# A change to a kernel

A Trainium2 kernel in raw Bass. Each change is traced through the code before it is run; then its result is given, and at the end why.

## The inputs

From the reference program:

~~~python
kernel_name = 'mk_xattn_ffn_d1_seqx_r2_861f9f'
~~~

The reference program's inputs, by name, type and shape:

~~~text
x: float32 [2, 2048, 512]
ctx_1024: float32 [2, 77, 512]
L0_xattn_Wq: float32 [512, 512]
L0_xattn_bq: float32 [512]
L0_xattn_Wk: float32 [512, 512]
L0_xattn_bk: float32 [512]
L0_xattn_Wv: float32 [512, 512]
L0_xattn_bv: float32 [512]
L0_xattn_Wo: float32 [512, 512]
L0_xattn_bo: float32 [512]
L0_ffn_w_gate: float32 [1408, 512]
L0_ffn_w_up: float32 [1408, 512]
L0_ffn_w_down: float32 [512, 1408]
~~~

## The kernel

This version passes the check below. Parts that the changes do not touch are left out, as marked.

~~~python
from collections import namedtuple
from contextlib import ExitStack
import numpy as np
import concourse.bass as bass
from concourse import mybir
F32 = mybir.dt.float32
F32R = mybir.dt.float32r
BF16 = mybir.dt.bfloat16
I16 = mybir.dt.int16
ACT = mybir.ActivationFunctionType
ALU = mybir.AluOpType
AX = mybir.AxisListType
P = 128
B, SEQ, E = 2, 2048, 512
CTX = 77
HEADS, HD = 16, 32
FF = 1408
EC = E // P
FC = FF // P
T = B * SEQ // P
TB = SEQ // P
SCALE = float(HD) ** -0.5
LN_EPS = 1e-5
MASKED = -1.0e30
S_BANKS = 3
S_HEADS = 6
S_PARTS = [(0, 0, 4), (1, 4, 6), (1, 6, 8), (2, 8, 12), (3, 12, 16)]
HALF_HEADS = HEADS // 2
HALF_ROWS = HALF_HEADS * CTX
PV_CHUNKS = -(-HALF_ROWS // P)
VW = HD + 1
def pv_chunk(k):
    lo, hi = k * P, min((k + 1) * P, HALF_ROWS)
    return hi - lo, lo // CTX, (hi - 1) // CTX
PLACED = sum(pv_chunk(k)[2] - pv_chunk(k)[1] + 1 for k in range(PV_CHUNKS))
PV_HEADS = max(pv_chunk(k)[2] - pv_chunk(k)[1] + 1 for k in range(PV_CHUNKS))
BLK = 16
QMAX = 6.0
TINY = 1e-12
TIES_DOWN = 1.0 - 2.0 ** -23
EXP_MASK = 0x7F80
HALF_BIT = 0x0040
ULP_SHIFT = 2.0 ** 22
ULP_FLOOR = 1.5 * ULP_SHIFT
RING = 5
GU_N = 352
GU = FF // GU_N
HQ_GROUPS = [(0, 4), (4, 8), (8, FC)]
SC = FC + EC
SB = SC * P // BLK
def valid(t):
    return not isinstance(t, int) or 0 <= t < T
def reached(value):
    return not isinstance(value, int) or value > 0
def bcast(ap, n):
    return ap.unsqueeze(2).to_broadcast([ap.shape[0], ap.shape[1], n])
def blocks(ap):
    return ap.rearrange("p (b k) -> p b k", k=BLK)
class Part:
    def __init__(self, lo=None, hi=None):
        self.cols = slice(lo, hi)
        self.blocks = slice(lo and lo // BLK, hi and hi // BLK)
ALL = Part()
class Quant:
    def __init__(self, ctx, nc, name, n):
        nb = n // BLK
        sb = lambda s, shape, dt=F32: ctx.enter_context(nc.sbuf_tensor(f"{name}_{s}", shape, dt))
        sem = lambda s: ctx.enter_context(nc.semaphore(f"{name}_{s}"))
# ... lines 69 to 75 left out
    def block_max(self, v, src, part=ALL):
        v.tensor_reduce(self.amax[:, part.blocks], blocks(src[:, part.cols]), AX.X, ALU.max,
                        apply_absolute_value=True).then_inc(self.amax_ready, 1)
    def block_scale(self, v, done, factor=1.0 / QMAX, part=ALL):
        v.wait_ge(self.amax_ready, done)
        v.tensor_scalar(self.scale[:, part.blocks], self.amax[:, part.blocks], factor, TINY,
                        ALU.mult, ALU.max).then_inc(self.scale_ready, 1)
    def invert(self, v, done, part=ALL):
        v.wait_ge(self.scale_ready, done)
        v.reciprocal(self.inv[:, part.blocks], self.scale[:, part.blocks]).then_inc(self.inv_ready, 1)
    def negate(self, v, done, factor=1.0, part=ALL):
        v.wait_ge(self.inv_ready, done)
        v.tensor_scalar(self.ninv[:, part.blocks], self.inv[:, part.blocks], factor, -TIES_DOWN,
                        ALU.mult, ALU.mult).then_inc(self.ninv_ready, 1)
    def divide(self, v, done, src, part=ALL):
        v.wait_ge(self.ninv_ready, done)
        v.tensor_tensor(blocks(self.z[:, part.cols]), blocks(src[:, part.cols]), bcast(self.ninv[:, part.blocks], BLK),
                        ALU.mult).then_inc(self.z_ready, 1)
    def shift(self, s, done, part=ALL):
        s.wait_ge(self.z_ready, done)
        s.activation(self.magic[:, part.cols], self.z[:, part.cols], ACT.Copy, scale=ULP_SHIFT).then_inc(self.shifted_ready, 1)
    def make_magic(self, v, done, part=ALL):
        v.wait_ge(self.shifted_ready, done)
        magic = self.magic[:, part.cols].bitcast(I16)
        v.tensor_scalar(magic, magic, EXP_MASK, HALF_BIT, ALU.bitwise_and, ALU.bitwise_or).then_inc(self.magic_ready, 1)
    def add_magic(self, v, done, part=ALL):
        v.wait_ge(self.magic_ready, done)
        v.scalar_tensor_tensor(out=self.z[:, part.cols], in0=self.magic[:, part.cols], scalar=ULP_FLOOR,
                               in1=self.z[:, part.cols], op0=ALU.max, op1=ALU.add).then_inc(self.sum_ready, 1)
    def take_magic(self, v, done, part=ALL):
# ... lines 106 to 108 left out
    def rescale(self, v, done, out, part=ALL):
        v.wait_ge(self.grid_ready, done)
        return v.tensor_tensor(blocks(out[:, part.cols]), blocks(self.z[:, part.cols]),
                               bcast(self.scale[:, part.blocks], BLK), ALU.mult)
# ... lines 113 to 120 left out
ROW = 2 * FF
KEPT = 3 * P
ROOM = ROW - KEPT
class Setup:
    def __init__(self, nc):
        with ExitStack() as sctx:
            def row(*tiles):
                sctx.enter_context(nc.sbuf_tensor(f"kept_{tiles[0][0]}", [P, KEPT], F32))
                made = [sctx.enter_context(nc.sbuf_tensor(name, shape, F32)) for name, shape in tiles]
                used = sum(int(np.prod(shape[1:])) for _, shape in tiles)
                sctx.enter_context(nc.sbuf_tensor(f"left_{tiles[0][0]}", [P, ROOM - used], F32))
                return made
# ... lines 133 to 136 left out
class Shared:
    def __init__(self, ctx, nc):
        sb = lambda name, shape, dt=F32: ctx.enter_context(nc.sbuf_tensor(name, shape, dt))
# ... lines 140 to 149 left out
        self.xn_ps = ctx.enter_context(nc.psum_tensor("xn_ps", [P, 512], F32))
        self.x1_stored, self.wd_stored = ctx.enter_context(nc.semaphore("x1_stored")), ctx.enter_context(nc.semaphore("wd_stored"))
GU_PIECES = 2 * FC
PIECES = GU_PIECES + FC
class FfnInput:
    def __init__(self, ctx, nc, k):
        sb = lambda name, shape: ctx.enter_context(nc.sbuf_tensor(name, shape, F32))
        sem = lambda name: ctx.enter_context(nc.semaphore(name))
# ... lines 158 to 166 left out
    def x1(self, t):
        return self.k.xin[:, (t + T) % RING, :]
    def load(self, sp, t, src):
        if reached(t):
            sp.wait_ge(self.x1_loaded, 16 * t)
        sp.dma_start(self.x1(t), src).then_inc(self.x1_loaded, 16)
# ... lines 173 to 188 left out
    def centre(self, act, t):
        act.wait_ge(self.nmean_ready, t + 1)
        act.wait_ge(self.x1_loaded, 16 * (t + 1))
        if reached(t):
            act.wait_ge(self.quant.z_ready, PIECES + t)
        act.activation(self.k.xn[:], self.x1(t), ACT.Identity, bias=self.nmean[:, 0:1], scale=1.0).then_inc(self.xc_ready, 1)
    def block_max(self, dve, t):
        dve.wait_ge(self.xc_ready, t + 1)
        self.quant.block_max(dve, self.k.xn[:])
    def invert(self, dve, t):
        dve.wait_ge(self.rstd_q_ready, t + 1)
        self.quant.block_scale(dve, PIECES + t + 1, factor=self.rstd_q[:, 0:1])
        self.quant.invert(dve, PIECES + t + 1)
    def divide(self, dve, t):
        self.quant.negate(dve, PIECES + t + 1, factor=self.rstd[:, 0:1])
        self.quant.divide(dve, PIECES + t + 1, self.k.xn[:])
# ... lines 205 to 212 left out
    def transpose(self, pe, t):
        pe.wait_ge(self.xq_ready, t + 1)
        if reached(t):
            pe.wait_ge(self.xql_ready, t)
        for c in range(EC):
            last = pe.transpose(self.k.xn_ps[:, c * P:(c + 1) * P], self.k.w_q[:, c * P:(c + 1) * P], self.k.ident[:])
        last.then_inc(self.xqT_done, 1)
    def high(self, act, t):
        act.wait_ge(self.xqT_done, t + 1)
        act.activation(self.k.xnh[:].rearrange("p c k -> p (c k)"), self.k.xn_ps[:], ACT.Copy).then_inc(self.xqh_ready, 1)
# ... lines 223 to 228 left out
def attention(nc, keep, k, f, x, ctx_in, Wq, bq, Wk, bk, Wv, bv, Wo, bo, w_gate, w_up, w_down, x1_dram, wd_dram):
    with ExitStack() as ctx:
        sb = lambda name, shape, dt=F32: ctx.enter_context(nc.sbuf_tensor(name, shape, dt))
        ps = lambda name, shape: ctx.enter_context(nc.psum_tensor(name, shape, F32))
        sem = lambda name: keep.enter_context(nc.semaphore(name))
        TP = 3
# ... lines 235 to 253 left out
        with ExitStack() as sctx:
            sps = lambda name, shape, dt=F32: sctx.enter_context(nc.psum_tensor(name, shape, dt))
# ... lines 256 to 297 left out
        LAST = T + 1
        LOOPS = [(4, TB), (TB + 1, GU_PIECES - 2), (GU_PIECES, T - 2)]
        def run(eng, iteration, a):
            for lo, hi in LOOPS + [(LAST + 1, LAST + 1)]:
                for one in range(a, lo):
                    iteration(one, one + 2)
                if lo < hi:
                    with eng.Fori(lo, hi) as i:
                        iteration(i, i + 2, down=(lo >= GU_PIECES))
                a = hi
        def piece(n):
            return not isinstance(n, int) or 0 <= n < PIECES
        def first_input(a, *tiles):
            return isinstance(a, int) and a - T + 1 in (tiles or (0, 1))
        def sp_part(sp):
            def load(t):
                if reached(t):
                    sp.wait_ge(x_loaded, 16 * t)
                sp.dma_start(xin[:, t % RING, :], x_t[t]).then_inc(x_loaded, 16)
            def store(t):
                sp.wait_ge(x1_ready, t + 1)
                if reached(t):
                    sp.wait_ge(x1_stored, 16 * t)
                sp.dma_start(x1_t[t], x1[:, t % 2, :]).then_inc(x1_stored, 16)
            def load_piece(n):
# ... lines 323 to 326 left out
                if n < GU_PIECES:
                    src = (w_gate, w_up)[n // FC].rearrange("(f p) d -> f p d", p=P)[n % FC]
                    dst = w_in[:, n % 2, :]
                else:
# ... lines 331 to 334 left out
            def store_piece(n):
# ... lines 336 to 338 left out
                if c >= 1:
                    sp.wait_ge(wd_stored, 16 * c)
                sp.dma_start(wd_dram[:, :, c, :], wd_out[:, c % 2].bitcast(F32)).then_inc(wd_stored, 16)
            def load_weight(i, w):
                sp.dma_start(w_nat[i][:], w.rearrange("(c p) d -> p c d", p=P)).then_inc(w_loaded[i], 16)
# ... lines 344 to 382 left out
        def pool_part(pool):
            def row_scale(t):
                pool.wait_ge(mv_ready, t + 1)
                if reached(t):
                    pool.wait_ge(rstd_ready, t)
                pool.tensor_tensor(veps[:], mv[:, 1:2], k.eps[:], ALU.add).then_inc(veps_ready, 1)
                pool.wait_ge(veps_ready, t + 1)
                pool.tensor_tensor(rstd[:], veps[:], k.half_neg[:], ALU.pow).then_inc(rstd_ready, 1)
            def add_bias(t):
                pool.wait_ge(xn_ready, t + 1)
                pool.tensor_tensor(xin[:, t % RING, :], xin[:, t % RING, :], bo_all[:], ALU.add).then_inc(xb_ready, 1)
            def divide_piece(n):
                wquant.divide(pool, n + 1, w_in[:, n % 2, :])
            def rescale_piece(n):
                if reached(n):
                    pool.wait_ge(wT_done, n)
                wquant.rescale(pool, n + 1, w_q[:]).then_inc(wq_ready, 1)
            def iteration(a, n, down=None):
                if piece(n):
                    divide_piece(n)
                    rescale_piece(n)
                if valid(a + 2):
                    row_scale(a + 2)
                    add_bias(a + 2)
            pool.memset(ident[:], 0.0).then_inc(ident_zero, 1)
            pool.memset(mask[:], 0.0).then_inc(ident_zero, 1)
            pool.wait_ge(ident_zero, 2)
            pool.affine_select(out=ident[:], in_=ident[:], compare_op=ALU.not_equal, fill=1.0, base=0,
                               pattern=[[-1, P]], channel_multiplier=1).then_inc(ident_ready, 1)
            pool.affine_select(out=mask[:], in_=mask[:], compare_op=ALU.is_ge, fill=MASKED, base=0,
                               pattern=[[-1, CTX]], channel_multiplier=1).then_inc(const_ready, 1)
            pool.memset(k.half_neg[:], -0.5).then_inc(const_ready, 1)
            pool.memset(k.eps[:], LN_EPS).then_inc(pool_consts, 1)
            pool.memset(k.minus_one[:], -1.0).then_inc(pool_consts, 1)
            pool.memset(k.over_qmax[:], 1.0 / QMAX).then_inc(pool_consts, 1)
            pool.memset(vext[:, :, :, :, HD:VW], 1.0).then_inc(const_ready, 1)
            pool.memset(kbd[:], 0.0).then_inc(zeroed, 1)
            pool.memset(vbd[:], 0.0).then_inc(zeroed, 1)
            pool.wait_ge(const_ready, 3)
            pool.wait_ge(pool_consts, 3)
            row_scale(0)
            row_scale(1)
            divide_piece(0)
            rescale_piece(0)
            divide_piece(1)
            pool.wait_ge(rows_loaded, 16)
            add_bias(0)
            rescale_piece(1)
            row_scale(2)
            divide_piece(2)
            add_bias(1)
            add_bias(2)
            rescale_piece(2)
            run(pool, iteration, 1)
            for t in range(3):
                f.scalars(pool, t)
        def pe_part(pe, first_gate, first_up):
            def lows_of(n):
                return max(0, min(n - EC, EC)) + max(0, n - 3 * EC)
            def weight_transposed(i):
                for d in range(EC):
                    n = i * EC + d
                    pe.wait_ge(w_loaded[4 if i == 0 and d >= EC // 2 else i], 16)
                    if n >= TP:
                        pe.wait_ge(wth_ready, n - TP + 1)
                        if reached(lows_of(n - TP + 1)):
                            pe.wait_ge(wtl_ready, lows_of(n - TP + 1))
                    if i == 3 and n % TP < 2:
                        pe.wait_ge(v_ready, n % TP + 1)
                    for c in range(EC):
# ... lines 453 to 492 left out
            def transpose_piece(n):
                pe.wait_ge(wq_ready, n + 1)
                if isinstance(n, int):
                    pe.wait_ge(xnl_ready, (1, 2, 2)[n] if n < 3 else min(n, T))
                    if n == 2:
# ... lines 498 to 519 left out
            def transpose_xn(t):
                pe.wait_ge(xn_ready, t + 1)
                if not isinstance(t, int) or t >= 2:
                    pe.wait_ge(wl_ready, t + 1 if not isinstance(t, int) else min(t + 1, PIECES))
                elif t == 1:
                    pe.wait_ge(wl_ready, 1)
# ... lines 526 to 533 left out
            def scores(a):
                pe.wait_ge(q_ready, a + 1)
                if reached(a):
                    pe.wait_ge(pT_ready, S_BANKS * a)
                if not reached(a):
                    pe.wait_ge(kbd_ready, 1)
                b = a // TB
                causal = isinstance(a, int) and a % TB == 0
                for i, (c, h0, h1) in enumerate(S_PARTS):
                    bank, o = h0 // S_HEADS, (h0 % S_HEADS) * CTX
# ... lines 544 to 547 left out
                    last = pe.matmul(out, qt[:, c, :], kbd[:, b, c, (h0 % 4) * CTX:(h0 % 4 + h1 - h0) * CTX],
                                     start=not causal, stop=True)
                    if i in (1, 3, 4):
                        last.then_inc(s_done, 1)
            def probs_v(t):
# ... lines 553 to 555 left out
                b = t // TB
                if not reached(t):
                    pe.wait_ge(v_placed[0], 16 * PLACED)
                    pe.wait_ge(wth_ready, 4 * EC)
                    pe.wait_ge(wtl_ready, 2 * EC)
                elif isinstance(t, int) and t == 1:
                    pe.wait_ge(v_placed[1], 16 * PLACED)
                for half in range(2):
# ... lines 564 to 570 left out
            def iteration(a, n, down=None):
                if valid(a):
                    project_q(a)
                if isinstance(a, int) and a == 1:
                    transpose_piece(2)
                if valid(a - 2):
                    transpose_att(a - 2)
                if valid(a - 1):
                    transpose_probs(a - 1)
                if valid(a):
                    transpose_q(a)
                if valid(a + 1):
                    transpose_xn(a + 1)
                if isinstance(a, int) and a == T:
                    first_gate(pe, 0)
                if isinstance(a, int) and a == T + 1:
                    first_gate(pe, 1)
                if valid(a - 2):
                    project_out(a - 2)
                if valid(a):
                    scores(a)
                if valid(a - 1):
                    probs_v(a - 1)
                if isinstance(a, int) and a == T:
                    first_up(pe)
                if piece(n):
                    transpose_piece(n)
                if first_input(a, 0):
                    pe.wait_ge(wl_ready, PIECES)
                    f.transpose(pe, 0)
# ... lines 601 to 617 left out
        def act_part(act):
# ... lines 619 to 628 left out
            def piece_high(n, down):
                act.wait_ge(wT_done, n + 1)
                if down:
                    c = n - GU_PIECES
                    if isinstance(c, int) and c >= 2:
                        act.wait_ge(wd_stored, 16 * (c - 1))
                    if not isinstance(c, int):
                        act.wait_ge(wd_stored, 16 * (c - 1))
                    dst = wd_out[:, c % 2, 0, :].rearrange("p (c k) -> p c k", k=P)
# ... lines 638 to 664 left out
            def iteration(a, n, down=None):
                down = n >= GU_PIECES if isinstance(n, int) else down
                if first_input(a, 0):
                    act.wait_ge(xnT_done, T)
                    f.centre(act, 0)
                if first_input(a, 1):
                    f.centre(act, 1)
                if first_input(a, 2):
                    f.centre(act, 2)
                if valid(a):
                    q_copy(a)
                if valid(a - 2):
                    att_high(a - 2)
                if valid(a - 1):
                    probs_copy(a - 1)
                if piece(n):
                    wquant.shift(act, n + 1)
                if first_input(a, 0, 1, 2):
                    wquant.shift(act, PIECES + a - T + 2)
                if valid(a + 1):
                    xn_high(a + 1)
                if valid(a):
                    exps(a)
                if piece(n):
                    piece_high(n, down)
                if first_input(a, 0):
                    act.wait_ge(q_done, T)
                    f.high(act, 0)
# ... lines 693 to 711 left out
        def dve_part(dve):
# ... lines 713 to 776 left out
            def iteration(a, n, down=None):
                down = n >= GU_PIECES if isinstance(n, int) else down
                w = w_in[:, n % 2, :]
                u = a - T + 1
                if piece(n):
                    dve.wait_ge(piece_loaded, 16 * (n + 1))
                    wquant.block_max(dve, w)
                if first_input(a, 0, 1, 2):
                    f.block_max(dve, u)
                if valid(a - 2):
                    att_low(a - 2)
                if first_input(a, 0, 1, 2):
                    f.invert(dve, u)
                    f.divide(dve, u)
                if piece(n):
                    wquant.block_scale(dve, n + 1)
                    wquant.invert(dve, n + 1)
                    wquant.negate(dve, n + 1)
                if valid(a):
                    q_bias(a)
                if piece(n):
                    wquant.make_magic(dve, n + 1)
                    wquant.add_magic(dve, n + 1)
                if first_input(a, 0, 1, 2):
                    wquant.make_magic(dve, PIECES + u + 1)
                    wquant.add_magic(dve, PIECES + u + 1)
                if first_input(a, 2):
                    f.grid(dve, u)
                if valid(a + 1):
                    xn_low(a + 1)
                if piece(n):
                    wquant.take_magic(dve, n + 1)
                if first_input(a):
                    wquant.take_magic(dve, PIECES + u + 1)
                if valid(a - 2):
                    residual(a - 2)
                if first_input(a):
                    if u == 0:
                        dve.wait_ge(wT_done, PIECES)
                    f.rescale(dve, u)
                if valid(a):
                    score_max(a)
                if valid(a + 2):
                    norm_stats(a + 2)
                elif a - T + 2 in (0, 1, 2):
                    f.norm_stats(dve, a - T + 2)
                if valid(a - 1):
                    normalise_att(a - 1)
                if valid(a + 2):
                    norm_apply(a + 2)
                if piece(n):
                    piece_low(n, down)
                if first_input(a, 0):
                    f.low(dve, 0)
# ... lines 831 to 872 left out
                wquant.take_magic(dve, n + 1)
            dve.wait_ge(ident_ready, 1)
            dve.tensor_copy(ident16[:], ident[:])
            norm_stats(0)
            biases()
            norm_apply(0)
            weight_low(1)
            xn_low(0)
            norm_stats(1)
            piece_scales(0)
            keys()
            norm_apply(1)
            piece_rounded(0)
            q_bias(0)
            piece_scales(1)
            values(0)
            piece_low(0, False)
            piece_rounded(1)
            score_max(0)
            xn_low(1)
            norm_stats(2)
            piece_scales(2)
            values(1)
            norm_apply(2)
            piece_low(1, False)
            weight_low(3)
            piece_rounded(2)
            piece_low(2, False)
            run(dve, iteration, 1)
        over = Over(q_done, q_ready, pT_ready, att_ready, wo_done, x1_ready, xb_ready)
        return Parts(sp_part, pool_part, pe_part, act_part, dve_part), over
def feed_forward(nc, keep, k, f, over, x1_dram, wd_dram, st_dram, out):
    with ExitStack() as ctx:
        sb = lambda name, shape, dt=F32: ctx.enter_context(nc.sbuf_tensor(name, shape, dt))
        sem = lambda name: keep.enter_context(nc.semaphore(name))
        ident = k.ident
        silu = sb("silu", [P, 2, GU_N])
        hid = sb("hid", [P, FF])
        wd = sb("wd", [P, 2, FC, E], F32R)
        hqf = sb("hqf", [P, FC, P])
        hqh, hql = sb("hqh", [P, FC, P], F32R), sb("hql", [P, FC, P], F32R)
        y = sb("y", [P, 2, E])
        hquant = Quant(ctx, nc, "hquant", FF)
        hg = sb("hg", [P, FF], BF16)
        hgt = sb("hgt", [P, FC, P], BF16)
        xgt = sb("xgt", [P, EC, P], BF16)
        xf = k.w_q[:].rearrange("p (c k) -> p c k", k=P)
        scale_cols = sb("scale_cols", [P, SB])
        scale_rows = sb("scale_rows", [SB, P])
        scale_wide = sb("scale_wide", [P, SC, P])
        ps = lambda name, shape: ctx.enter_context(nc.psum_tensor(name, shape, F32))
        g_ps = ps("g_ps", [P, 2, 512])
        u_ps = ps("u_ps", [P, 2, 512])
        hq_ps = ps("hq_ps", [P, 2, 4, P])
        d_ps = ps("d_ps", [P, E])
        wd_loaded = sem("wd_loaded")
        xqh, xql, xquant = k.xnh, k.xnl, k.quant
        gate_done, up_done, silu_ready, hid_ready = (sem(n) for n in ("gate_done", "up_done", "silu_ready", "hid_ready"))
        cols_ready, rows_done, rows_ready = sem("cols_ready"), sem("rows_done"), sem("rows_ready")
        rows_stored, wide_loaded, hgt_loaded = sem("rows_stored"), sem("wide_loaded"), sem("hgt_loaded")
        xgt_loaded, xf_ready = sem("xgt_loaded"), sem("xf_ready")
        x_wide_loaded, first_cols_ready = sem("x_wide_loaded"), sem("first_cols_ready")
        hqf_ready, hqh_ready, hql_ready = sem("hqf_ready"), sem("hqh_ready"), sem("hql_ready")
        last_ready, lastT_done, lasth_ready, lastl_ready = (sem(n) for n in (
            "last_ready", "lastT_done", "lasth_ready", "lastl_ready"))
        down_done, y_ready, y_stored = sem("down_done"), sem("y_ready"), sem("y_stored")
        x1_t = x1_dram.rearrange("(t p) d -> t p d", p=P)
        out_t = out.rearrange("b (t p) d -> (b t) p d", p=P)
        NG = len(HQ_GROUPS)
        END = T - 1
        lasth, lastl = (w[:, 0, 0:FF].rearrange("p (c k) -> p c k", k=P) for w in (k.wguh, k.wgul))
        FIRST_PART, LAST_PART = Part(None, 2 * GU_N), Part(2 * GU_N, None)
        def looped(t):
            return not isinstance(t, int) or 0 <= t < END
        def direct(t):
            return not isinstance(t, int) or 2 <= t < T
        def rounded(a):
            if not isinstance(a, int):
                return a + 2
            return {0: 3, 1: None}.get(a, a + 2 if a + 2 < T else None)
        def halves_of(t):
            if isinstance(t, int) and t == 1:
                return hqh[:, 0:EC, :], hql[:, 0:EC, :]
            return xqh, xql
        def is_end(t):
            return isinstance(t, int) and t == END
        def is_pen(t):
            return isinstance(t, int) and t == END - 1
        LOOP_FROM, LOOP_TO = 4, T - 2
        MID = HQ_GROUPS[1][1]
        penh, penl = (w[:, 1, 0:FF].rearrange("p (c k) -> p c k", k=P) for w in (k.wguh, k.wgul))
        def high_of(t):
            return lasth if is_end(t) else penh if is_pen(t) else hqh[:]
        def low_of(t):
            return lastl if is_end(t) else penl if is_pen(t) else hql[:]
        def sum_of(t):
            return u_ps[:, 1, :] if is_end(t) else u_ps[:, 0, :] if is_pen(t) else d_ps[:]
        def run(eng, iteration):
            for a in range(LOOP_FROM):
                iteration(a)
            with eng.Fori(LOOP_FROM, LOOP_TO) as a:
                iteration(a)
            for a in range(LOOP_TO, T):
                iteration(a)
        def attention_over(eng):
            eng.wait_ge(over.wo_done, T)
            eng.wait_ge(over.x1_ready, T)
            eng.wait_ge(over.xb_ready, T)
            eng.wait_ge(k.wd_stored, 16 * FC)
            eng.wait_ge(k.x1_stored, 16 * T)
        def first_gate(pe, c):
            if c == 0:
                pe.wait_ge(f.xqh_ready, 1)
                pe.wait_ge(f.xql_ready, 1)
                pe.wait_ge(over.q_taken, T)
            else:
                pe.wait_ge(over.probsT_taken, S_BANKS * T)
            cols = slice(c * GU_N, (c + 1) * GU_N)
            split_matmuls(pe, g_ps[:, c, 0:GU_N], [
                (xqh[:, d, :], xql[:, d, :], k.wguh[:, d, cols], k.wgul[:, d, cols]) for d in range(EC)
            ]).then_inc(gate_done, 1)
        def first_up(pe):
            cols = slice(FF, FF + GU_N)
            split_matmuls(pe, u_ps[:, 0, 0:GU_N], [
                (xqh[:, d, :], xql[:, d, :], k.wguh[:, d, cols], k.wgul[:, d, cols]) for d in range(EC)
            ]).then_inc(up_done, 1)
        def sp_part(sp):
            def store(t):
                sp.wait_ge(y_ready, t + 1)
                if reached(t):
                    sp.wait_ge(y_stored, 16 * t)
                sp.dma_start(out_t[t], y[:, t % 2, :]).then_inc(y_stored, 16)
            def scales_out(t):
                sp.wait_ge(rows_ready, t + 1)
                if reached(t):
                    sp.wait_ge(x_wide_loaded, 16 * (P // BLK) * t)
                    sp.wait_ge(wide_loaded, 16 * (P // BLK) * t)
                sp.dma_start(st_dram.rearrange("b (c k) -> (b c) k", k=P), scale_rows[:]).then_inc(rows_stored, 16)
            def grid_transposed(t):
                sp.wait_ge(hquant.grid_ready, t + 1)
                if reached(t):
                    sp.wait_ge(hqf_ready, t)
                sp.dma_start_transpose(hgt[:], hg[:]).then_inc(hgt_loaded, 16)
            def scales_in(t):
                sp.wait_ge(rows_stored, 16 * (t + 1))
                if reached(t):
                    sp.wait_ge(xf_ready, t)
                for b in range(P // BLK):
                    sp.dma_start(scale_wide[b * BLK:(b + 1) * BLK, FC:SC, :].rearrange("p c k -> p (c k)"),
                                 st_dram[b:b + 1, FC * P:SC * P].to_broadcast([BLK, EC * P])).then_inc(x_wide_loaded, 16)
                if reached(t):
                    sp.wait_ge(hqf_ready, t)
                for b in range(P // BLK):
                    sp.dma_start(scale_wide[b * BLK:(b + 1) * BLK, 0:FC, :].rearrange("p c k -> p (c k)"),
                                 st_dram[b:b + 1, 0:FC * P].to_broadcast([BLK, FC * P])).then_inc(wide_loaded, 16)
            def x_transposed(t):
                sp.wait_ge(xquant.grid_ready, PIECES + t + 1)
                if reached(t - 2):
                    sp.wait_ge(xf_ready, t - 2)
                sp.dma_start_transpose(xgt[:], xquant.magic[:]).then_inc(xgt_loaded, 16)
            attention_over(sp)
            sp.dma_start(wd[:, 0].bitcast(F32), wd_dram[:, 0]).then_inc(wd_loaded, 16)
            for a in range(T + 3):
                if valid(a - 3):
                    store(a - 3)
                    if a - 3 + RING < T:
                        f.load(sp, a - 3 + RING, x1_t[a - 3 + RING])
                if looped(a - 1):
                    scales_out(a - 1)
                    scales_in(a - 1)
                    grid_transposed(a - 1)
                if a == 1:
                    sp.dma_start(wd[:, 1].bitcast(F32), wd_dram[:, 1]).then_inc(wd_loaded, 16)
                if direct(a + 2):
                    x_transposed(a + 2)
            sp.wait_ge(y_stored, 16 * T)
        def pool_part(pool):
            def iteration(a):
                if rounded(a) is not None:
                    f.scalars(pool, rounded(a))
            run(pool, iteration)
        def pe_part(pe):
            def gate(t, c):
                if c == 0:
                    pe.wait_ge(f.xqh_ready, t + 1)
                    pe.wait_ge(f.xql_ready, t + 1)
                high, low = halves_of(t)
                cols = slice(c * GU_N, (c + 1) * GU_N)
                if reached(GU * t + c - 1):
                    pe.wait_ge(silu_ready, GU * t + c - 1)
                split_matmuls(pe, g_ps[:, c % 2, 0:GU_N], [
                    (high[:, d, :], low[:, d, :], k.wguh[:, d, cols], k.wgul[:, d, cols]) for d in range(EC)
                ]).then_inc(gate_done, 1)
            def up(t, c):
                high, low = halves_of(t)
                cols = slice(FF + c * GU_N, FF + (c + 1) * GU_N)
                if reached(GU * t + c - 1):
                    pe.wait_ge(hid_ready, GU * t + c - 1)
                split_matmuls(pe, u_ps[:, c % 2, 0:GU_N], [
                    (high[:, d, :], low[:, d, :], k.wguh[:, d, cols], k.wgul[:, d, cols]) for d in range(EC)
                ]).then_inc(up_done, 1)
            def scales_transposed(t):
                pe.wait_ge(cols_ready, t + 1)
                if reached(t):
                    pe.wait_ge(rows_ready, t)
                else:
                    pe.wait_ge(first_cols_ready, 1)
                    pe.wait_ge(over.att_ready, 2 * T)
                pe.transpose(hq_ps[0:SB, 0, 0, :], scale_cols[:], ident[:]).then_inc(rows_done, 1)
            def last_transposed(g):
                pe.wait_ge(last_ready, 1 if g == 0 else 2)
                if g < 2:
                    pe.wait_ge(rows_ready, END)
                else:
                    pe.wait_ge(lastl_ready, g - 1)
                c0, c1 = HQ_GROUPS[g]
                for c in range(c0, c1):
                    transposed = pe.transpose(hq_ps[:, g % 2, c - c0, :], hquant.z[:, c * P:(c + 1) * P], ident[:])
                transposed.then_inc(lastT_done, 1)
            def down(t, c0=0, c1=FC):
                if c0 == 0:
                    if is_pen(t) or is_end(t):
                        pe.wait_ge(hid_ready, GU * T)
                    elif reached(t):
                        pe.wait_ge(y_ready, t)
                    else:
                        pe.wait_ge(wd_loaded, 16 * 2)
                        pe.wait_ge(over.x1_ready, T)
                    if not is_end(t):
                        pe.wait_ge(hqh_ready, t + 1)
                        pe.wait_ge(hql_ready, t + 1)
                high, low, total = high_of(t), low_of(t), sum_of(t)
                for g, (first, end) in enumerate(HQ_GROUPS):
                    for c in range(max(first, c0), min(end, c1)):
                        if is_end(t) and c == first:
                            pe.wait_ge(lasth_ready, g + 1)
                            pe.wait_ge(lastl_ready, g + 1)
                        pe.matmul(total, high[:, c, :], wd[:, 0, c, :], start=(c == 0), stop=False)
                        pe.matmul(total, high[:, c, :], wd[:, 1, c, :], start=False, stop=False)
                        summed = pe.matmul(total, low[:, c, :], wd[:, 0, c, :], start=False, stop=(c == FC - 1))
                if c1 == FC:
                    summed.then_inc(down_done, 1)
            def iteration(a):
                if valid(a) and reached(a):
                    gate(a, 0)
                    up(a, 0)
                if looped(a - 1):
                    scales_transposed(a - 1)
                if valid(a):
                    if reached(a):
                        gate(a, 1)
                    up(a, 1)
                    if not reached(a):
                        f.transpose(pe, 1)
                    gate(a, 2)
                    up(a, 2)
                    gate(a, 3)
                    up(a, 3)
                if valid(a - 2):
                    down(a - 2)
            run(pe, iteration)
            last_transposed(0)
            down(END - 1, 0, MID)
            last_transposed(1)
            last_transposed(2)
            down(END - 1, MID, FC)
            down(END)
        def act_part(act):
            def silu_of_gate(t, c):
                if not reached(GU * t + c):
                    act.wait_ge(over.q_done, T)
                act.wait_ge(gate_done, GU * t + c + 1)
                if reached(GU * t + c - 1):
                    act.wait_ge(hid_ready, GU * t + c - 1)
                act.activation(silu[:, c % 2, :], g_ps[:, c % 2, 0:GU_N], ACT.Silu).then_inc(silu_ready, 1)
            def turn_scales(t):
                act.wait_ge(hquant.scale_ready, t + 1)
                if reached(t):
                    act.wait_ge(rows_done, t)
                turned = scale_cols[:].rearrange("p (b c) -> p b c", c=SC)
                last = act.activation(turned[:, :, 0:FC], hquant.scale[:].rearrange("p (c b) -> p b c", c=FC), ACT.Copy)
                if reached(t) and direct(t + 2):
                    act.wait_ge(xquant.scale_ready, PIECES + t + 3)
                    last = act.activation(turned[:, :, FC:SC], xquant.scale[:].rearrange("p (c b) -> p b c", c=EC), ACT.Copy)
                last.then_inc(cols_ready, 1)
            def turn_first_scales():
                attention_over(act)
                act.wait_ge(xquant.scale_ready, PIECES + 3)
                turned = scale_cols[:].rearrange("p (b c) -> p b c", c=SC)
                act.activation(turned[:, :, FC:SC], xquant.scale[:].rearrange("p (c b) -> p b c", c=EC),
                               ACT.Copy).then_inc(first_cols_ready, 1)
            def scale_rows_out(t):
                act.wait_ge(rows_done, t + 1)
                if reached(t):
                    act.wait_ge(rows_stored, 16 * t)
                act.activation(scale_rows[:], hq_ps[0:SB, 0, 0, :], ACT.Copy).then_inc(rows_ready, 1)
            def hq_high(t):
                act.wait_ge(hqf_ready, t + 1)
                if is_pen(t):
                    act.wait_ge(up_done, GU * T)
                elif reached(t):
                    act.wait_ge(down_done, t)
                else:
                    act.wait_ge(up_done, GU * 2)
                act.activation(high_of(t), hqf[:], ACT.Copy).then_inc(hqh_ready, 1)
            def last_high(g):
                act.wait_ge(lastT_done, g + 1)
                c0, c1 = HQ_GROUPS[g]
                act.activation(lasth[:, c0:c1, :], hq_ps[:, g % 2, 0:c1 - c0, :], ACT.Copy).then_inc(lasth_ready, 1)
            def x_high(t):
                act.wait_ge(xf_ready, t - 1)
                act.wait_ge(up_done, GU if isinstance(t, int) and t == 2 else GU * t)
                act.activation(xqh[:], xf, ACT.Copy).then_inc(f.xqh_ready, 1)
            def first_high():
                act.wait_ge(f.xqT_done, 2)
                act.activation(halves_of(1)[0].rearrange("p c k -> p (c k)"), k.xn_ps[:], ACT.Copy).then_inc(f.xqh_ready, 1)
            def iteration(a):
                first = isinstance(a, int) and a < 3
                x = rounded(a)
                if not reached(a):
                    turn_first_scales()
                if looped(a - 1):
                    turn_scales(a - 1)
                    if not first:
                        hquant.shift(act, a)
                if valid(a):
                    silu_of_gate(a, 0)
                if looped(a - 1):
                    scale_rows_out(a - 1)
                    if first:
                        hquant.shift(act, a)
                if looped(a - 2):
                    hq_high(a - 2)
                if valid(a):
                    silu_of_gate(a, 1)
                if not reached(a):
                    first_high()
                if x is not None:
                    f.centre(act, x)
                    act.wait_ge(xgt_loaded, 16 * (x - 2))
                    xquant.shift(act, PIECES + x + 1)
                if valid(a):
                    silu_of_gate(a, 2)
                if is_end(a):
                    hquant.shift(act, T, FIRST_PART)
                if valid(a):
                    silu_of_gate(a, 3)
                if direct(a + 1):
                    x_high(a + 1)
            run(act, iteration)
            hq_high(END - 1)
            last_high(0)
            hquant.shift(act, T + 1, LAST_PART)
            last_high(1)
            last_high(2)
        def dve_part(dve):
            def gate_times_up(t, c):
                if not reached(GU * t + c):
                    dve.wait_ge(over.q_done, T)
                dve.wait_ge(silu_ready, GU * t + c + 1)
                dve.wait_ge(up_done, GU * t + c + 1)
                dve.tensor_tensor(hid[:, c * GU_N:(c + 1) * GU_N], u_ps[:, c % 2, 0:GU_N], silu[:, c % 2, :],
                                  ALU.mult).then_inc(hid_ready, 1)
            def grid(t):
                dve.wait_ge(hquant.sum_ready, t + 1)
                if reached(t):
                    dve.wait_ge(hgt_loaded, 16 * t)
                dve.scalar_tensor_tensor(out=hg[:], in0=hquant.magic[:], scalar=ULP_FLOOR, in1=hquant.z[:],
                                         op0=ALU.max, op1=ALU.subtract).then_inc(hquant.grid_ready, 1)
            def hq_full(t):
                dve.wait_ge(hgt_loaded, 16 * (t + 1))
                dve.wait_ge(wide_loaded, 16 * (P // BLK) * (t + 1))
                dve.tensor_tensor(hqf[:], hgt[:], scale_wide[:, 0:FC, :], ALU.mult).then_inc(hqf_ready, 1)
            def hq_low(t):
                dve.wait_ge(hqh_ready, t + 1)
                dve.tensor_tensor(low_of(t), hqf[:], high_of(t).bitcast(F32), ALU.subtract).then_inc(hql_ready, 1)
            def last_low(g):
                dve.wait_ge(lasth_ready, g + 1)
                c0, c1 = HQ_GROUPS[g]
                dve.tensor_tensor(lastl[:, c0:c1, :], hq_ps[:, g % 2, 0:c1 - c0, :], lasth[:, c0:c1, :].bitcast(F32),
                                  ALU.subtract).then_inc(lastl_ready, 1)
            def divide_last(part, done):
                hquant.block_scale(dve, done, part=part)
                hquant.invert(dve, done, part=part)
                hquant.negate(dve, done, part=part)
                hquant.divide(dve, done, hid[:], part)
            def round_last(part, done):
                hquant.make_magic(dve, done, part)
                hquant.add_magic(dve, done, part)
                hquant.take_magic(dve, done, part)
                hquant.rescale(dve, done, hquant.z[:], part).then_inc(last_ready, 1)
            def add_residual(t):
                dve.wait_ge(down_done, t + 1)
                if reached(t - 1):
                    dve.wait_ge(y_stored, 16 * (t - 1))
                dve.tensor_tensor(y[:, t % 2, :], sum_of(t), f.x1(t), ALU.add).then_inc(y_ready, 1)
            def x_full(t):
                dve.wait_ge(xgt_loaded, 16 * (t - 1))
                dve.wait_ge(x_wide_loaded, 16 * (P // BLK) * (t - 1))
                dve.tensor_tensor(xf, xgt[:], scale_wide[:, FC:SC, :], ALU.mult).then_inc(xf_ready, 1)
            def x_low(t):
                dve.wait_ge(f.xqh_ready, t + 1)
                dve.tensor_tensor(xql[:], xf, xqh[:].bitcast(F32), ALU.subtract).then_inc(f.xql_ready, 1)
            def first_low():
                attention_over(dve)
                dve.wait_ge(f.xqh_ready, 2)
                dve.tensor_tensor(halves_of(1)[1].rearrange("p c k -> p (c k)"), k.xn_ps[:],
                                  halves_of(1)[0].rearrange("p c k -> p (c k)").bitcast(F32),
                                  ALU.subtract).then_inc(f.xql_ready, 1)
            def iteration(a):
                h, x = looped(a - 1), rounded(a)
                second = isinstance(a, int) and a == 1
                done = a
                if h:
                    hquant.block_max(dve, hid[:])
                    if reached(a - 1):
                        dve.wait_ge(cols_ready, a - 1)
                    hquant.block_scale(dve, done)
                    hquant.invert(dve, done)
                    hquant.negate(dve, done)
                    hquant.divide(dve, done, hid[:])
                if looped(a - 2):
                    hq_full(a - 2)
                if valid(a - 3):
                    add_residual(a - 3)
                if second:
                    dve.wait_ge(hquant.z_ready, done)
                    gate_times_up(a, 0)
                if h:
                    hquant.make_magic(dve, done)
                    hquant.add_magic(dve, done)
                if valid(a) and not second:
                    gate_times_up(a, 0)
                if h:
                    grid(a - 1)
                if x is not None:
                    f.norm_stats(dve, x)
                if valid(a):
                    gate_times_up(a, 1)
                if not reached(a):
                    first_low()
                if x is not None:
                    f.block_max(dve, x)
                    if reached(a):
                        dve.wait_ge(cols_ready, a)
                    else:
                        dve.wait_ge(first_cols_ready, 1)
                    f.invert(dve, x)
                    f.divide(dve, x)
                if looped(a - 2):
                    hq_low(a - 2)
                if valid(a):
                    gate_times_up(a, 2)
                if x is not None:
                    xquant.make_magic(dve, PIECES + x + 1)
                    xquant.add_magic(dve, PIECES + x + 1)
                if direct(a + 1):
                    x_full(a + 1)
                if x is not None:
                    f.grid(dve, x)
                if second:
                    x_low(a + 1)
                if is_end(a):
                    dve.wait_ge(hid_ready, GU * a + 2)
                    dve.wait_ge(cols_ready, END)
                    hquant.block_max(dve, hid[:], FIRST_PART)
                    divide_last(FIRST_PART, T)
                    round_last(FIRST_PART, T)
                    hq_full(END - 1)
                if valid(a):
                    gate_times_up(a, 3)
                if direct(a + 1) and not second:
                    x_low(a + 1)
                if valid(a):
                    dve.wait_ge(hid_ready, GU * (a + 1))
            run(dve, iteration)
            hquant.block_max(dve, hid[:], LAST_PART)
            hq_low(END - 1)
            divide_last(LAST_PART, T + 1)
            last_low(0)
            round_last(LAST_PART, T + 1)
            add_residual(T - 3)
            last_low(1)
            last_low(2)
            add_residual(T - 2)
            add_residual(T - 1)
        return Parts(sp_part, pool_part, pe_part, act_part, dve_part), first_gate, first_up
def program(nc, x, ctx_in, Wq, bq, Wk, bk, Wv, bv, Wo, bo, w_gate, w_up, w_down, out):
    x1_dram = nc.dram_tensor("x1_dram", (B * SEQ, E), F32, kind="Internal").ap()
    wd_dram = nc.dram_tensor("wd_dram", (P, 2, FC, E), F32, kind="Internal").ap()
    st_dram = nc.dram_tensor("st_dram", (P // BLK, SC * P), F32, kind="Internal").ap()
    with ExitStack() as ctx:
        k = Shared(ctx, nc)
        f = FfnInput(ctx, nc, k)
        att, over = attention(nc, ctx, k, f, x, ctx_in, Wq, bq, Wk, bk, Wv, bv, Wo, bo, w_gate, w_up, w_down, x1_dram,
                              wd_dram)
        ffn, first_gate, first_up = feed_forward(nc, ctx, k, f, over, x1_dram, wd_dram, st_dram, out)
        block = ctx.enter_context(nc.Block())
        @block.sync
        def _(sp):
            att.sp(sp)
            ffn.sp(sp)
        @block.gpsimd
        def _(pool):
            att.pool(pool)
            ffn.pool(pool)
        @block.tensor
        def _(pe):
            att.pe(pe, first_gate, first_up)
            ffn.pe(pe)
        @block.scalar
        def _(act):
            att.act(act)
            ffn.act(act)
        @block.vector
        def _(dve):
            att.dve(dve)
            ffn.dve(dve)
_INS = ['x', 'ctx_1024', 'L0_xattn_Wq', 'L0_xattn_bq', 'L0_xattn_Wk', 'L0_xattn_bk', 'L0_xattn_Wv', 'L0_xattn_bv',
        'L0_xattn_Wo', 'L0_xattn_bo', 'L0_ffn_w_gate', 'L0_ffn_w_up', 'L0_ffn_w_down']
def kernel(**inputs):
# ... lines 1394 to 1398 left out
    for name in _INS:
        a = _np.ascontiguousarray(inputs[name])
        arrays[f"in_{name}_dram"] = a
        args.append(nc.dram_tensor(f"in_{name}_dram", a.shape, mybir.dt.from_np(a.dtype), kind="ExternalInput").ap())
    args.append(nc.dram_tensor("out_0_dram", (B, SEQ, E), F32, kind="ExternalOutput").ap())
# ... lines 1404 to 1407 left out
~~~

## The check

Each version is built for the chip and then run in the instruction-level simulator with its race detector on. The run must end, and the outputs must be finite and agree with the reference within bounds. A version can fail by a data race, a semaphore race, a deadlock, NaN or inf, wrong values, a read of memory that it has not written, or a refusal by the build. The simulator fills memory that was never written with NaN and refuses most reads of bytes that still belong to an earlier tile. The race detector takes semaphore waits and drains, with what follows from them, as order. Queue order serves between TensorE's matmuls and transposes, except in the row-tile case below; on another engine it does not order a compute instruction's write after an earlier compute instruction's read, whatever the distance. It also counts as data races, when nothing orders them, two engines on one PSUM bank and 32-partition quadrant, reads included; two matmuls from different row tiles of one tiling mode into one bank and quadrant; and two Pool instructions in which different Q7 cores both read or both write the same 16 partitions, the cores being counted from each operand's start partition. A wait on an engine's compute instruction covers its earlier compute instructions. Most reads of SBUF or PSUM bytes last written under another tensor's name are refused, padding included.

## Change 1, to the kernel above

~~~diff
--- before.py
+++ after.py
@@ -959,6 +959,7 @@
         def is_pen(t):
             return isinstance(t, int) and t == END - 1
         LOOP_FROM, LOOP_TO = 4, T - 2
+        WD_PARTS = [(0, 6), (6, 9), (9, FC)]
         MID = HQ_GROUPS[1][1]
         penh, penl = (w[:, 1, 0:FF].rearrange("p (c k) -> p c k", k=P) for w in (k.wguh, k.wgul))
         def high_of(t):
@@ -1013,25 +1014,28 @@
                 if reached(t):
                     sp.wait_ge(hqf_ready, t)
                 sp.dma_start_transpose(hgt[:], hg[:]).then_inc(hgt_loaded, 16)
-            def scales_in(t):
+            def x_scales_in(t):
                 sp.wait_ge(rows_stored, 16 * (t + 1))
                 if reached(t):
                     sp.wait_ge(xf_ready, t)
                 for b in range(P // BLK):
                     sp.dma_start(scale_wide[b * BLK:(b + 1) * BLK, FC:SC, :].rearrange("p c k -> p (c k)"),
                                  st_dram[b:b + 1, FC * P:SC * P].to_broadcast([BLK, EC * P])).then_inc(x_wide_loaded, 16)
+            def scales_in(t):
                 if reached(t):
                     sp.wait_ge(hqf_ready, t)
                 for b in range(P // BLK):
                     sp.dma_start(scale_wide[b * BLK:(b + 1) * BLK, 0:FC, :].rearrange("p c k -> p (c k)"),
                                  st_dram[b:b + 1, 0:FC * P].to_broadcast([BLK, FC * P])).then_inc(wide_loaded, 16)
+            def load_down(part):
+                c0, c1 = WD_PARTS[part]
+                sp.dma_start(wd[:, :, c0:c1].bitcast(F32), wd_dram[:, :, c0:c1]).then_inc(wd_loaded, 16)
             def x_transposed(t):
                 sp.wait_ge(xquant.grid_ready, PIECES + t + 1)
                 if reached(t - 2):
                     sp.wait_ge(xf_ready, t - 2)
                 sp.dma_start_transpose(xgt[:], xquant.magic[:]).then_inc(xgt_loaded, 16)
             attention_over(sp)
-            sp.dma_start(wd[:, 0].bitcast(F32), wd_dram[:, 0]).then_inc(wd_loaded, 16)
             for a in range(T + 3):
                 if valid(a - 3):
                     store(a - 3)
@@ -1039,12 +1043,17 @@
                         f.load(sp, a - 3 + RING, x1_t[a - 3 + RING])
                 if looped(a - 1):
                     scales_out(a - 1)
+                    x_scales_in(a - 1)
+                    if a == 2:
+                        load_down(2)
                     scales_in(a - 1)
                     grid_transposed(a - 1)
                 if a == 1:
-                    sp.dma_start(wd[:, 1].bitcast(F32), wd_dram[:, 1]).then_inc(wd_loaded, 16)
+                    load_down(1)
                 if direct(a + 2):
                     x_transposed(a + 2)
+                if a == 0:
+                    load_down(0)
             sp.wait_ge(y_stored, 16 * T)
         def pool_part(pool):
             def iteration(a):
@@ -1096,7 +1105,6 @@
                     elif reached(t):
                         pe.wait_ge(y_ready, t)
                     else:
-                        pe.wait_ge(wd_loaded, 16 * 2)
                         pe.wait_ge(over.x1_ready, T)
                     if not is_end(t):
                         pe.wait_ge(hqh_ready, t + 1)
@@ -1104,6 +1112,8 @@
                 high, low, total = high_of(t), low_of(t), sum_of(t)
                 for g, (first, end) in enumerate(HQ_GROUPS):
                     for c in range(max(first, c0), min(end, c1)):
+                        if not reached(t) and c in [first_of for first_of, _ in WD_PARTS]:
+                            pe.wait_ge(wd_loaded, 16 * ([first_of for first_of, _ in WD_PARTS].index(c) + 1))
                         if is_end(t) and c == first:
                             pe.wait_ge(lasth_ready, g + 1)
                             pe.wait_ge(lastl_ready, g + 1)
@@ -1116,11 +1126,14 @@
                 if valid(a) and reached(a):
                     gate(a, 0)
                     up(a, 0)
-                if looped(a - 1):
+                third = isinstance(a, int) and a == 2
+                if looped(a - 1) and not third:
                     scales_transposed(a - 1)
                 if valid(a):
                     if reached(a):
                         gate(a, 1)
+                    if third:
+                        scales_transposed(a - 1)
                     up(a, 1)
                     if not reached(a):
                         f.transpose(pe, 1)
@@ -1189,8 +1202,6 @@
             def iteration(a):
                 first = isinstance(a, int) and a < 3
                 x = rounded(a)
-                if not reached(a):
-                    turn_first_scales()
                 if looped(a - 1):
                     turn_scales(a - 1)
                     if not first:
@@ -1206,6 +1217,7 @@
                 if valid(a):
                     silu_of_gate(a, 1)
                 if not reached(a):
+                    turn_first_scales()
                     first_high()
                 if x is not None:
                     f.centre(act, x)
@@ -1281,7 +1293,7 @@
                                   ALU.subtract).then_inc(f.xql_ready, 1)
             def iteration(a):
                 h, x = looped(a - 1), rounded(a)
-                second = isinstance(a, int) and a == 1
+                second, third = (isinstance(a, int) and a == one for one in (1, 2))
                 done = a
                 if h:
                     hquant.block_max(dve, hid[:])
@@ -1311,6 +1323,8 @@
                     gate_times_up(a, 1)
                 if not reached(a):
                     first_low()
+                if third:
+                    hq_low(a - 2)
                 if x is not None:
                     f.block_max(dve, x)
                     if reached(a):
@@ -1319,7 +1333,7 @@
                         dve.wait_ge(first_cols_ready, 1)
                     f.invert(dve, x)
                     f.divide(dve, x)
-                if looped(a - 2):
+                if looped(a - 2) and not third:
                     hq_low(a - 2)
                 if valid(a):
                     gate_times_up(a, 2)
~~~

### Trace

**Step 1. Hunks in order.**
- `WD_PARTS = [(0, 6), (6, 9), (9, FC)]`: new chunk ranges over FC = 11.
- `scales_in` is split into `x_scales_in` (x_wide_loaded) and `scales_in` (wide_loaded). `load_down(part)` is new and adds 16 to `wd_loaded`.
- SP start: the load of `wd[:, 0]` goes.
- SP loop: part 0 at the end of a=0, part 1 at a=1 (replacing `wd[:, 1]`), part 2 at a=2 between the two scale loads.
- PE `down`: `wait_ge(wd_loaded, 32)` goes; waits for 16, 32 and 48 come at c = 0, 6 and 9 of t=0.
- PE a=2: `scales_transposed(1)` moves behind `gate(2, 1)`; it touches hq_ps and rows_done.
- ACT a=0: `turn_first_scales`, with its `attention_over`, moves behind `silu_of_gate(0, 1)`.
- DVE a=2: `hq_low(0)` moves ahead of `f.block_max(4)`.

**Step 2. Shapes and coverage of the wd loads.** `wd` is [P, 2, 11, 512], and so is `wd_dram`. The parts cover chunks 0-5, 6-8 and 9-10 in both halves, so all 11 are written. Source and destination slices match, the bitcast keeps 4 bytes, and dim 0 is the partitions. `attention_over(sp)` still stands before the loop, with `wd_stored >= 16 * FC`, so the DRAM source is complete. Coverage is sound.

**Step 3. Does each wait fall on its chunk?** In `down(0)`, c runs 0-3, 4-7, 8-10 through HQ_GROUPS. The test `c in [0, 6, 9]` fires inside groups 0, 1 and 2, with index+1 = 1, 2, 3. The thresholds 16, 32, 48 precede the first matmul on each part. For t ≥ 1 no wait is made, but PE has already passed 48 by then. The nominal numbers fit.

**Step 4. Can the wait for 16 be met by something other than part 0?** `load_down` is a bare `sp.dma_start(...).then_inc(wd_loaded, 16)` with no wait on `wd_loaded` in front. SP's sequence:
- a=0: `x_transposed(2)`, then part 0.
- a=1: `scales_out(0)` waits rows_ready 1; `x_scales_in(0)` waits rows_stored 16; `grid_transposed(0)` waits grid_ready 1; then part 1.
- a=2: `scales_out(1)` waits rows_ready 2, x_wide_loaded 128, wide_loaded 128; `x_scales_in(1)` waits rows_stored 32 and xf_ready 1; then part 2.

The only waiter on `wd_loaded` is PE in `down(0)`, at PE a=2. None of SP's a=1 waits descends from that PE wait: rows_ready 1 comes from `scales_transposed(0)` at PE a=1; grid_ready 1 comes from DVE a=1. Both precede `down(0)`. Nothing orders part 1 behind part 0's completion.

Part 2: rows_ready 2 comes from `scales_transposed(1)`, at PE a=2 after `gate(2, 1)`, still ahead of `down(0)`. xf_ready 1 is DVE a=1. So parts 1 and 2 can both be in flight when PE reaches `down(0)`.

**Step 5. Does SP's queue order close it?** The Trainium skill's page on DMA says completion is not FIFO per issuing engine. It says that when two in-flight DMAs share a semaphore, early engine completions of the later one can fill the count for the earlier. Each DMA's 16 is made of separate per-engine increments. Thus early increments of part 2 can satisfy a threshold while part 1 has not fully landed. The 32 threshold is exposed to part 2 in this way. The 48 threshold, the full sum, is unambiguous. The former code waited only for 32 out of two loads, which was also the full sum. The other repeated streams do chain: `store` waits `y_stored, 16 * t`, and `x_transposed` waits xf_ready, which follows a wait on xgt_loaded. This one does not. The suspicion therefore stands as a semaphore race, with unordered reads of `wd` behind it.

**Step 6. Does PE's a=2 move deadlock?** `gate(2, 1)` needs silu_ready 8, and `up(2, 0)` needs hid_ready 7, both from t=1. `scales_transposed(1)` needs cols_ready 2, from `turn_scales(1)` at the head of ACT a=2, which needs rows_done 1 and xquant.scale_ready PIECES+4 (x=3, DVE a=0). ACT does `silu_of_gate(2, 0)`, whose gate is already issued, then `scale_rows_out(1)` for rows_done 2. PE reaches that without any silu from t=2. No cycle.

**Step 7. hq_low(0) moved.** It waits hqh_ready 1; ACT issues `hq_high(0)` before `silu_of_gate(2, 1)`, after hqf_ready 1 (DVE, earlier in a=2) and up_done 8. The eighth up ends tile 1's use of `hqh[:, 0:EC]` and `hql[:, 0:EC]`, so writing hql is ordered. It needs nothing later from DVE.

**Step 8. Splitting scales_in.** At a=2 `scales_in(1)` still waits hqf_ready 1, from `hq_full(0)`, which needs only loads issued at SP a=1. Part 2 sits between without a wait, so SP does not stall.

**Step 9. turn_first_scales moved.** DVE a=0 waits first_cols_ready after `first_low`; ACT posts it after two silus, whose gates were issued inside attention. No cycle appears. The move also takes `attention_over` from in front of the first writes of `silu`, and thereby of `hid` through silu_ready 1. Those now have q_done T and gate_done 1 in front, but not x1_stored, nor, for `silu`, wo_done T. Which attention tensors lay on those bytes is in omitted lines (235 to 253), so this remains undecided. scale_cols itself is still written behind `attention_over(act)`.

**Step 10. Weighing.** Shapes, coverage, the PE move and the hq_low move hold. The silu/hid reuse is possible trouble but unseen. The firm fault is `wd_loaded`: a partial wait while unchained DMAs raise it, an ordering that the dependency structure lacks on every schedule. The forecast is that the detector reports a semaphore race on `wd_loaded` at the partial waits in `down(0)`; a data race on `wd` or on reused bytes ranks second.

Verdict before the run: it fails with a semaphore race (chance of passing: 5 in 100).

### Result

The version failed with a semaphore race.

~~~text
SemaphoreRace: PE (I-3330) waits for semaphore $189 wd_loaded >= 32, which can be met by SP (I-425) (incremented it to 32) and also by SP (I-443) (incremented it to 48): on hardware the wait may pass after either.
~~~

## Trying a fix

Steps 4 and 5 found it: I-425 is part 1 and I-443 is part 2 of `load_down`, so PE's wait for 32 in `down(0)` can count I-443's increments. A repair must order each load behind its predecessor's full count, which also covers the wait for 16.

~~~diff
--- before.py
+++ after.py
@@ -1030,4 +1030,6 @@
             def load_down(part):
                 c0, c1 = WD_PARTS[part]
+                if reached(part):
+                    sp.wait_ge(wd_loaded, 16 * part)
                 sp.dma_start(wd[:, :, c0:c1].bitcast(F32), wd_dram[:, :, c0:c1]).then_inc(wd_loaded, 16)
             def x_transposed(t):
~~~

Part 1 is now issued after `wd_loaded` reaches 16 and part 2 after 32, so an increment that a PE wait does not count follows those it does. The waited DMAs need nothing later from SP, so no cycle forms, and no semaphore is added. The remaining risk is step 9: `silu` and `hid` are first written without `attention_over`, on bytes whose attention tensors are in left-out lines. It was not reported so far. Chance of passing: 85 in 100.

The patched version passed the check.

The pass confirms that with each load issued behind its predecessor's full count, neither the semaphore race nor a deadlock is reported; the patched version was not run on a chip. The patch cures the fault. It gives up having loads of `wd` in flight together, and SP's later work now queues behind these waits. Ordering each load behind its predecessor's full count is one repair, not the only one as the try says: a separate semaphore for each part would also keep the counts apart. No race was reported on the reuse of bytes in step 9, whose attention tensors are in left-out lines.

## Why change 1 failed

The deciding rule comes from the Trainium skill's DMA page: up to 16 engines each post a +1, completion is not FIFO per issuing engine, and a later DMA's early increments can fill an earlier one's count. An increment that a wait does not count is safe when it is ordered after the wait or after the increments counted; part 2's, at the wait for 32, was neither. The earlier kernel had two loads and a single wait of `16 * 2`, the full sum. A chip could be harmed: matmuls on chunks 6 to 8 may read parts of `wd` that have not landed (not run).

The trace in hindsight. Steps 4 and 5 decided it: SP's waits at a=1 and a=2 were traced and none found to descend from PE's `wd_loaded` wait, then the completion rule was applied. Step 4's list leaves out the waits of `x_transposed(3)`, which SP passes after part 1 and before part 2: grid_ready PIECES + 4 comes from DVE a=0 and xf_ready 1 from DVE a=1, so they do not descend from `down(0)` either. The message names the wait for 32, which step 5 covered; it does not name the wait for 16, and why is not shown.

Step 9 left the silu/hid reuse undecided on omitted lines. The patched version keeps that move and passes, so the checker reports no race there; the chip is not settled by that. The same pass agrees with steps 6 to 8, which found no deadlock or unordered write, though no run tested those hunks alone.

To carry over. When one DMA load with a full-sum wait is split into several loads on a shared semaphore, check for each partial threshold whether every later load on that semaphore is issued only after that wait or after the increments it counts; if neither, a partial threshold can be ambiguous, while the full sum proves landing.
